# A change to a kernel

A Trainium2 kernel in Tile for eight cores. Each change is traced through the code before it is run; then its result is given, and at the end why.

## The inputs

From the reference program:

~~~python
kernel_name = 'mk_adj_preln_d1_adj_r2_ff9b28'
_drawn_inputs = setup_float32
def setup_float32(seed: int=0):
    np.random.seed(seed)
    _w = jnp.asarray
    def _rec_inputs():
        import jax
        import jax.numpy as jnp
        _gk = jax.random.key(0)
        x = -0.0005963 + 1.001 * jax.random.normal(jax.random.fold_in(_gk, 1), (2048, 256), jnp.float32)
        _w = (1.0 + jnp.arange(2048, dtype=jnp.float32)) ** (-0.5)
        _w = _w / _w.mean()
        _pij = jnp.clip(0.0078125 * _w[:, None] * _w[None, :], 0.0, 1.0)
        _a = jax.random.uniform(jax.random.fold_in(_gk, 2), (2048, 2048)) < _pij
        _af = _a.astype(jnp.float32)
        adj = _af
        return (x, adj)
    x, adj = _rec_inputs()
    def _L0_gnn_setup():
        import jax, jax.numpy as jnp
        import numpy as np
        N = 3072
        D_IN = 256
        D_OUT = 256
        DENSITY = 0.005
        key = jax.random.key(0)
        ks = jax.random.split(key, 12)
        x = jax.random.normal(ks[0], (N, D_IN), dtype=jnp.float32)
        adj_a = (jax.random.uniform(ks[1], (N, N)) < DENSITY).astype(jnp.float32)
        adj_b = (jax.random.uniform(ks[2], (N, N)) < DENSITY).astype(jnp.float32)
        W_sa = jax.random.normal(ks[3], (D_IN, D_OUT), dtype=jnp.float32) * (1.414 / np.sqrt(D_IN + D_OUT))
        a_sa = jax.random.normal(ks[4], (1, 2 * D_OUT), dtype=jnp.float32) * (1.414 / np.sqrt(1 + 2 * D_OUT))
        stdv = 1.0 / np.sqrt(D_OUT)
        W_gcnb = jax.random.uniform(ks[5], (D_IN, D_OUT), minval=-stdv, maxval=stdv, dtype=jnp.float32)
        b_gcnb = jax.random.uniform(ks[6], (D_OUT,), minval=-stdv, maxval=stdv, dtype=jnp.float32)
        s = 1.0 / np.sqrt(2 * D_IN)
        Wa = jax.random.uniform(ks[7], (1, 2 * D_IN), minval=-s, maxval=s, dtype=jnp.float32)
        ba = jax.random.uniform(ks[8], (1,), minval=-s, maxval=s, dtype=jnp.float32)
        Wb = jax.random.uniform(ks[9], (1, 2 * D_IN), minval=-s, maxval=s, dtype=jnp.float32)
        bb = jax.random.uniform(ks[10], (1,), minval=-s, maxval=s, dtype=jnp.float32)
        return {'x': x, 'adj_a': adj_a, 'adj_b': adj_b, 'W_sa': W_sa, 'a_sa': a_sa, 'W_gcnb': W_gcnb, 'b_gcnb': b_gcnb, 'Wa': Wa, 'ba': ba, 'Wb': Wb, 'bb': bb}
    _L0_gnn_all = _L0_gnn_setup()
    _L0_gnn_in = {k: v for k, v in _L0_gnn_all.items() if k in ('W_sa', 'a_sa', 'W_gcnb', 'b_gcnb', 'Wa', 'ba', 'Wb', 'bb')}
    del _L0_gnn_all
    return {'x': x, 'adj': adj, 'L0_gnn_W_sa': _L0_gnn_in['W_sa'], 'L0_gnn_a_sa': _L0_gnn_in['a_sa'], 'L0_gnn_W_gcnb': _L0_gnn_in['W_gcnb'], 'L0_gnn_b_gcnb': _L0_gnn_in['b_gcnb'], 'L0_gnn_Wa': _L0_gnn_in['Wa'], 'L0_gnn_ba': _L0_gnn_in['ba'], 'L0_gnn_Wb': _L0_gnn_in['Wb'], 'L0_gnn_bb': _L0_gnn_in['bb']}
def setup_float32(seed=0):
    import zlib
    import numpy as np
    out = dict(_drawn_inputs(seed))
    spreads = {}
    factors = {'L0_gnn_W_sa': 2.942, 'L0_gnn_a_sa': 8.0, 'L0_gnn_b_gcnb': 23.426, 'L0_gnn_Wa': 4.262}
    for name, (base, spread) in spreads.items():
        noise = np.random.default_rng([zlib.crc32(name.encode()), seed]).standard_normal(out[name].shape)
        drawn = base * np.exp(spread * noise) if base else spread * noise
        out[name] = jnp.asarray(drawn.astype(out[name].dtype))
    for name, factor in factors.items():
        out[name] = (out[name] * factor).astype(out[name].dtype)
    return out
def setup_inputs():
    return {k: jnp.asarray(v).astype(jnp.bfloat16) for k, v in setup_float32(0).items()}
~~~

## The kernel

This version passes the check below.

~~~python
from concourse import mybir
from concourse.masks import make_identity
from concourse.libnrt import logical_to_physical_core_id, PhysicalAddress, get_dma_mask_from_physical
F32 = mybir.dt.float32
BF = mybir.dt.bfloat16
F16 = mybir.dt.float16
OP = mybir.AluOpType
ACT = mybir.ActivationFunctionType
C8 = ("core_a", "core_b", "hbm")
def input_shard_spec():
    return {"x": (C8, None), "adj": (C8, None)}
def kernel(tc, ins, outs):
    nc = tc.nc
    x, adj, out = ins["x"], ins["adj"], outs[0]
    W_sa, a_sa, W_g, b_g = ins["L0_gnn_W_sa"], ins["L0_gnn_a_sa"], ins["L0_gnn_W_gcnb"], ins["L0_gnn_b_gcnb"]
    Wa, ba, Wb, bb = ins["L0_gnn_Wa"], ins["L0_gnn_ba"], ins["L0_gnn_Wb"], ins["L0_gnn_bb"]
    D = 256
    ET_ = mybir.EngineType
    with tc.sbuf_pool(name="sb", bufs=1) as p, tc.psum_pool(name="rot", bufs=4) as rp, \
            tc.psum_pool(name="acc", bufs=1) as accp, \
            tc.manual_schedule(engines={ET_.PE, ET_.DVE, ET_.Activation, ET_.Pool, ET_.SP}):
        xs = p.tile([128, 2, D], BF, name="xs")
        arow = p.tile([128, 512], BF, name="arow")
        rows = p.tile([128, 512 * 2], BF, name="rows")
        brow = p.tile([128, D + 2], BF, name="brow")
        nc.vector.memset(arow[:], 0.0)
        nc.gpsimd.memset(rows[:], 0.0)
        nc.vector.memset(brow[:], 0.0)
        wsa = p.tile([128, 2, D], BF, name="wsa")
        ad = [p.tile([128, 2, 512], BF, name="ad%d" % k) for k in range(4)]
        wg = p.tile([128, 2, D + 2], BF, name="wg")
        av = adj[:, :].rearrange("(t p) j -> p t j", p=128)
        def load_adj(eng, k):
            eng.dma_start(out=ad[k][:], in_=av[:, :, k * 512:(k + 1) * 512])
        nc.sync.dma_start(out=xs[:], in_=x[:, :].rearrange("(t p) d -> p t d", p=128))
        nc.scalar.dma_start(out=wsa[:], in_=W_sa[:, :].rearrange("(k p) d -> p k d", p=128))
        nc.sync.dma_start(out=arow[0:1, :], in_=a_sa[:, :])
        load_adj(nc.scalar, 0)
        nc.sync.dma_start(out=rows[0:1, 0:512], in_=Wa[:, :])
        nc.sync.dma_start(out=rows[0:1, 512:1024], in_=Wb[:, :])
        nc.sync.dma_start(out=brow[0:1, 0:D], in_=b_g[:].unsqueeze(0))
        nc.sync.dma_start(out=wg[:, :, 0:D], in_=W_g[:, :].rearrange("(k p) d -> p k d", p=128))
        load_adj(nc.sync, 1)
        load_adj(nc.sync, 2)
        load_adj(nc.sync, 3)
        bab = p.tile([128, 2], BF, name="bab")
        nc.sync.dma_start(out=bab[:, 0:1], in_=ba[:].unsqueeze(0).to_broadcast([128, 1]))
        nc.sync.dma_start(out=bab[:, 1:2], in_=bb[:].unsqueeze(0).to_broadcast([128, 1]))
        epst = p.tile([128, 1], F32, name="epst")
        nc.vector.memset(epst[:], 1e-5)
        sq = p.tile([128, 4], F32, name="sq")
        nc.scalar.activation(sq[:, 2:3], epst[:], ACT.Sqrt)
        ones = p.tile([128, 256], BF, name="ones")
        nc.vector.memset(ones[:], 1.0)
        ident = p.tile([128, 128], BF, name="ident")
        make_identity(nc, ident[:])
        lneps = p.tile([128, 1], F32, name="lneps")
        nc.vector.memset(lneps[:], -11.512925464970229)
        oall = p.tile([128, 2, 8, 256], BF, name="oall")
        gall = [p.tile([128, 8, D + 2], BF, name="gall%d" % t) for t in range(2)]
        wall = [p.tile([128, 8, D + 2], BF, name="wall%d" % t) for t in range(2)]
        srall = p.tile([128, 8, 2], F32, name="srall")
        y = p.tile([128, 2, D], BF, name="y")
        gw = [p.tile([128, D + 2], BF, name="gw%d" % t) for t in range(2)]
        hw = [p.tile([128, D + 2], BF, name="hw%d" % t) for t in range(2)]
        PA = [accp.tile([128, D + 2], F32, name="PA%d" % i) for i in range(2)]
        EH = [accp.tile([128, D + 2], F32, name="EH%d" % i) for i in range(2)]
        def bank(shape, dt, name):
            return rp.tile(shape, dt, name=name, tag="rot")
        def warm(n):
            for _ in range(n):
                nc.tensor.matmul(EH[0][:, 0:256], ones[:, 0:128], ones[:], start=True, stop=True)
        with tc.collective(replica_groups=[list(range(8))], shared_outs=[srall[:], gall[0][:], gall[1][:], wall[0][:], wall[1][:], oall[:]], sems=10) as cc:
            s = cc.sems
            def gather(dst, src, sem):
                inc = cc.remote_dma_broadcast_einops(dst[:], src[:], remote_sem=sem, repeat="R p f -> S p R f")
                cc.wait_inc(sem, inc, acquire=[dst[:]])
            xh = p.tile([128, 2, D], F32, name="xh")
            nc.gpsimd.tensor_scalar_add(xh[:], xs[:], 0.5)
            st = p.tile([128, 2, 6], F32, name="st")
            mv = p.tile([128, 2, 2], F32, name="mv")
            rstd = p.tile([128, 2], F32, name="rstd")
            g = p.tile([128, 2, D], BF, name="g")
            h = [p.tile([128, D], BF, name="h%d" % t) for t in range(2)]
            nc.vector.bn_stats(st[:, 0, :], xs[:, 0, :])
            nc.vector.bn_aggr(mv[:, 0, :], st[:, 0, :])
            nc.scalar.activation(sq[:, 0:1], mv[:, 0, 1:2], ACT.Sqrt, bias=epst[:])
            nc.vector.bn_stats(st[:, 1, :], xs[:, 1, :])
            nc.vector.tensor_scalar(g[:, 0, :], xs[:, 0, :], mv[:, 0, 0:1], 0.0, op0=OP.subtract, op1=OP.max)
            nc.vector.reciprocal(rstd[:, 0:1], sq[:, 0:1])
            nc.vector.bn_aggr(mv[:, 1, :], st[:, 1, :])
            nc.vector.tensor_scalar_mul(h[0][:], g[:, 0, :], rstd[:, 0:1])
            warm(10)
            pac = EH[1][:, 16:20].rearrange("p (k s) -> p k s", k=2)
            for ko in range(2):
                for s_ in range(2):
                    nc.tensor.matmul(pac[:, ko, s_:s_ + 1], arow[:, s_ * 256 + ko * 128:s_ * 256 + (ko + 1) * 128], ones[:, 0:1], start=True, stop=True)
            acol = p.tile([128, 2, 2], BF, name="acol")
            nc.scalar.copy(acol[:], pac)
            wsaT = p.tile([128, 2, D], BF, name="wsaT")
            pw = bank([128, 2, D], BF, "pw")
            for k in range(2):
                for ko in range(2):
                    nc.tensor.transpose(pw[:, ko, k * 128:(k + 1) * 128], wsa[:, k, ko * 128:(ko + 1) * 128], ident[:])
            nc.scalar.activation(sq[:, 1:2], mv[:, 1, 1:2], ACT.Sqrt, bias=epst[:])
            nc.scalar.activation(sq[:, 3:4], sq[:, 2:3], ACT.Exp)
            nc.vector.tensor_scalar(g[:, 1, :], xs[:, 1, :], mv[:, 1, 0:1], 0.0, op0=OP.subtract, op1=OP.max)
            nc.vector.tensor_copy(wsaT[:], pw[:])
            nc.vector.reciprocal(rstd[:, 1:2], sq[:, 1:2])
            adT = p.tile([128, 2, 8, 256], BF, name="adT")
            Q = p.tile([128, 2, 8, 256], BF, name="Q")
            pts = {}
            def adj_t(k, rs=(0, 1)):
                pt = pts[k] if k in pts else bank([128, 2, 2, 256], BF, "pt")
                for r in rs:
                    for t in range(2):
                        for ih in range(2):
                            c = (r * 2 + t) * 128
                            nc.tensor.transpose(pt[:, t, r, ih * 128:(ih + 1) * 128], ad[k][:, ih, c:c + 128], ident[:])
                pts[k] = pt
            def adj_evac(k, on_act):
                sl = adT[:, :, 2 * k:2 * k + 2, :]
                (nc.scalar.copy if on_act else nc.vector.tensor_copy)(sl, pts[k][:])
            def adj_mask(k):
                nc.vector.tensor_scalar(Q[:, :, 2 * k:2 * k + 2, :], adT[:, :, 2 * k:2 * k + 2, :], 0.0, None, op0=OP.not_equal)
            hT = p.tile([128, 2, 256], BF, name="hT")
            wc = p.tile([128, 2, 4], BF, name="wc")
            pwl = EH[1][:, 0:4].rearrange("p (k s) -> p k s", k=2)
            pg = EH[1][:, 8:16]
            pgv = pg.rearrange("p (n h k) -> p h k n", n=2, h=2)
            prow = EH[0][:, 0:8].rearrange("p (t n) -> p t n", t=2)
            def h_transpose(t):
                ph = bank([128, 2, 128], BF, "ph")
                for k in range(2):
                    nc.tensor.transpose(ph[:, k, :], h[t][:, k * 128:(k + 1) * 128], ident[:])
                return ph
            warm(2)
            ph0 = h_transpose(0)
            nc.vector.tensor_copy(hT[:, :, 0:128], ph0[:])
            nc.vector.tensor_scalar_mul(h[1][:], g[:, 1, :], rstd[:, 1:2])
            for n, base in enumerate((0, 512)):
                for q in range(4):
                    nc.tensor.matmul(pg[:, n * 4 + q:n * 4 + q + 1], rows[:, base + q * 128:base + (q + 1) * 128], ones[:, 0:1], start=True, stop=True)
            for k in range(2):
                for ko in range(2):
                    nc.tensor.matmul(pwl[:, k, :], wsaT[:, ko, k * 128:(k + 1) * 128], acol[:, ko, :], start=(ko == 0), stop=(ko == 1))
            for ih in range(2):
                nc.tensor.matmul(PA[ih][:], ones[:, 0:128], brow[:], start=True, stop=False)
            nc.vector.tensor_copy(wg[:, :, D:D + 2], pgv[:, 0])
            nc.vector.tensor_copy(wc[:, :, 2:4], pgv[:, 1])
            nc.vector.tensor_copy(wc[:, :, 0:2], pwl)
            wl = p.tile([128, 2, 128], BF, name="wl")
            nc.vector.tensor_copy(wl[:], wc[:, :, 0:1].to_broadcast([128, 2, 128]))
            ph1 = h_transpose(1)
            nc.vector.tensor_copy(hT[:, :, 128:256], ph1[:])
            pgw = []
            def g_part(t):
                t_ = bank([128, D + 2], F32, "pgw%d" % t)
                for k in range(2):
                    nc.tensor.matmul(t_[:], hT[:, k, t * 128:(t + 1) * 128], wg[:, k, :], start=(k == 0), stop=(k == 1))
                nc.scalar.copy(gw[t][:], t_[:])
            g_part(0)
            adj_t(0, (0,))
            for t in range(2):
                for k in range(2):
                    nc.tensor.matmul(prow[:, t, :], hT[:, k, t * 128:(t + 1) * 128], wc[:, k, :], start=(t == 0 and k == 0), stop=(t == 1 and k == 1))
            psl = EH[1][:, 0:256]
            for k in range(2):
                nc.tensor.matmul(psl, wl[:, k, :], hT[:, k, :], start=(k == 0), stop=(k == 1))
            adj_t(0, (1,))
            sr = p.tile([128, 2], F32, name="sr")
            nc.vector.tensor_copy(sr[:], prow[:, :, 1])
            own = p.tile([128, 2, 4], F32, name="own")
            nc.vector.tensor_copy(own[:], prow)
            fb = p.tile([128, 2], BF, name="fb")
            nc.scalar.activation(fb[:], sr[:], ACT.Exp, scale=-0.01)
            adj_evac(0, True)
            g_part(1)
            adj_t(1)
            SL = p.tile([128, 256], F16, name="SL")
            nc.vector.tensor_copy(SL[:], psl)
            gather(srall, sr, s[5])
            gather(gall[0], gw[0], s[6])
            gather(gall[1], gw[1], s[7])
            ff = p.tile([128, 2], F32, name="ff")
            nc.gpsimd.tensor_copy(ff[:], fb[:])
            for t in range(2):
                nc.gpsimd.tensor_copy(hw[t][:, D:D + 2], fb[:, t:t + 1].to_broadcast([128, 2]))
            M = p.tile([128, 2, 8, 256], F16, name="M")
            X = p.tile([128, 2, 8, 256], BF, name="X")
            ET = p.tile([128, 2, 8, 256], BF, name="ET")
            def m_part(t, rs):
                for r in rs:
                    nc.vector.tensor_scalar(M[:, t, r, :], SL[:], srall[:, r, t:t + 1], 0.0, op0=OP.add, op1=OP.max)
            def x_part(t, rs):
                gs = slice(rs[0], rs[-1] + 1)
                nc.scalar.activation(X[:, t, gs, :], M[:, t, gs, :], ACT.Exp, scale=-0.99)
            def tt_part(eng, t, rs):
                gs = slice(rs[0], rs[-1] + 1)
                eng.tensor_tensor(ET[:, t, gs, :], X[:, t, gs, :], Q[:, t, gs, :], op=OP.mult)
            def a_part(t, rs, stop=False):
                for r in rs:
                    for ih in range(2):
                        nc.tensor.matmul(PA[ih][:], adT[:, t, r, ih * 128:(ih + 1) * 128], gall[t][:, r, :],
                                         start=False, stop=(stop and r == rs[-1]))
            def e_part(ih, t, rs, start=False, stop=False):
                for r in rs:
                    nc.tensor.matmul(EH[ih][:], ET[:, t, r, ih * 128:(ih + 1) * 128], wall[t][:, r, :],
                                     start=(start and r == rs[0]), stop=(stop and r == rs[-1]))
            G0, G1 = range(0, 4), range(4, 8)
            adj_t(2)
            phw = bank([128, 2, D], F32, "phw")
            for t in range(2):
                for k in range(2):
                    nc.tensor.matmul(phw[:, t, :], hT[:, k, t * 128:(t + 1) * 128], wsa[:, k, :], start=(t == 0 and k == 0), stop=(t == 1 and k == 1))
            adj_t(3)
            adj_evac(2, True)
            m_part(0, G0)
            adj_evac(1, False)
            for t in range(2):
                nc.scalar.activation(hw[t][:, 0:D], phw[:, t, :], ACT.Copy, scale=ff[:, t:t + 1])
            for t in range(2):
                nc.gpsimd.tensor_tensor(own[:, t, 2:4], own[:, t, 2:4], bab[:], op=OP.add)
            gather(wall[0], hw[0], s[8])
            gather(wall[1], hw[1], s[9])
            x_part(0, G0)
            m_part(0, G1)
            x_part(0, G1)
            adj_mask(0)
            adj_mask(1)
            adj_evac(3, True)
            tt_part(nc.gpsimd, 0, G0)
            m_part(1, G0)
            x_part(1, G0)
            m_part(1, G1)
            x_part(1, G1)
            adj_mask(2)
            adj_mask(3)
            tt_part(nc.gpsimd, 0, range(4, 6))
            eps = p.tile([128, 2], F32, name="eps")
            nc.scalar.activation(eps[:], own[:, :, 0], ACT.Exp, scale=0.01, bias=lneps[:])
            a_part(0, range(6))
            a_part(1, range(6))
            a_part(0, range(6, 8))
            a_part(1, range(6, 8), stop=True)
            e_part(0, 0, G0, start=True)
            tt_part(nc.vector, 0, range(6, 8))
            gl = p.tile([128, 2, 2], F32, name="gl")
            gt = p.tile([128, 2, 2], F32, name="gt")
            gate = p.tile([128, 2, 2], F32, name="gate")
            z1 = p.tile([128, 2, D], F32, name="z1")
            tt_part(nc.vector, 1, G0)
            for ih in range(2):
                nc.vector.tensor_tensor(gl[:, ih, :], PA[ih][:, D:D + 2], own[:, ih, 2:4], op=OP.add)
            nc.scalar.activation(gt[:], gl[:], ACT.Tanh, scale=0.5)
            tt_part(nc.vector, 1, G1)
            nc.vector.tensor_scalar(gate[:], gt[:], 0.5, 0.5, op0=OP.mult, op1=OP.add)
            for ih in range(2):
                nc.scalar.activation(z1[:, ih, :], PA[ih][:, 0:D], ACT.Copy, scale=gate[:, ih, 1:2])
            rga = p.tile([128, 2], F32, name="rga")
            nc.vector.tensor_scalar_max(rga[:], gate[:, :, 0], 1e-20)
            nc.vector.reciprocal(rga[:], rga[:])
            e_part(0, 0, G1)
            e_part(0, 1, G0)
            e_part(0, 1, G1, stop=True)
            e_part(1, 0, G0, start=True)
            e_part(1, 0, G1)
            e_part(1, 1, G0)
            e_part(1, 1, G1, stop=True)
            den = p.tile([128, 2, 2], F32, name="den")
            z = p.tile([128, 2, D], F32, name="z")
            th = p.tile([128, 2, D], F32, name="th")
            def den_part(ih):
                nc.vector.tensor_scalar(den[:, ih, 0:1], EH[ih][:, D:D + 1], eps[:, ih:ih + 1], rga[:, ih:ih + 1], op0=OP.add, op1=OP.mult)
                nc.vector.reciprocal(den[:, ih, 1:2], den[:, ih, 0:1])
            def z_part(ih):
                nc.vector.scalar_tensor_tensor(z[:, ih, :], EH[ih][:, 0:D], den[:, ih, 1:2], z1[:, ih, :], op0=OP.mult, op1=OP.add)
                nc.scalar.activation(th[:, ih, :], z[:, ih, :], ACT.Tanh, scale=0.5)
            def y_part(ih):
                nc.vector.scalar_tensor_tensor(y[:, ih, :], th[:, ih, :], 0.5, xh[:, ih, :], op0=OP.mult, op1=OP.add)
            den_part(0)
            z_part(0)
            y_part(0)
            den_part(1)
            z_part(1)
            y_part(1)
            ov = out[:, :].rearrange("(r t p) d -> p t r d", r=8, t=2)
            for ih in range(2):
                nc.scalar.dma_start(out=ov[:, ih, 0], in_=y[:, ih])
            pieces = [(0, 0, 64, nc.sync), (0, 64, 128, nc.scalar), (1, 0, 32, nc.sync), (1, 32, 96, nc.scalar), (1, 96, 128, nc.sync)]
            for arm in tc.SwitchCoreId([ET_.Pool, ET_.SP, ET_.Activation], n=128):
                rank = arm.logical % 8
                phys = [logical_to_physical_core_id(arm.logical - rank + r, arm.node_id_4, trn_type="TRN2") for r in range(8)]
                dst = PhysicalAddress.from_phys(phys[0], node_id=arm.node_id_4)
                for n, (ih, p0, p1, eng) in enumerate(pieces):
                    if rank:
                        cc.remote_dma(oall[p0:p1, ih, rank], y[p0:p1, ih], remote_sem=s[n], pid=dst.pnc, routing_id=dst.rid,
                                      dma_engine_mask=get_dma_mask_from_physical(arm.pa.phys, phys[0]))
                    else:
                        tot = sum(bin(get_dma_mask_from_physical(q, phys[0])).count("1") for q in phys[1:])
                        cc.wait_inc(s[n], tot, acquire=[oall[p0:p1, ih]])
                        eng.dma_start(out=ov[p0:p1, ih, 1:8], in_=oall[p0:p1, ih, 1:8])
~~~

## The check

Each version is built for the chip and then run in the instruction-level simulator with its race detector on. The run must end, and the outputs must be finite and agree with the reference within bounds. A version can fail by a data race, a semaphore race, a deadlock, NaN or inf, wrong values, a read of memory that it has not written, or a refusal by the build. The simulator fills memory that was never written with NaN and refuses most reads of bytes that still belong to an earlier tile. Tile gives a tile its slot at its first write; tiles of one tag take their slots in the order in which the code first writes them, while other ready work may be reordered; a deadlock over slots is found when the kernel is built. The race detector takes semaphore waits and drains, with what follows from them, as order. Queue order serves between TensorE's matmuls and transposes, except in the row-tile case below; on another engine it does not order a compute instruction's write after an earlier compute instruction's read, whatever the distance. It also counts as data races, when nothing orders them, two engines on one PSUM bank and 32-partition quadrant, reads included; two matmuls from different row tiles of one tiling mode into one bank and quadrant; and two Pool instructions in which different Q7 cores both read or both write the same 16 partitions, the cores being counted from each operand's start partition. A wait on an engine's compute instruction covers its earlier compute instructions. Most reads of SBUF or PSUM bytes last written under another tensor's name are refused, padding included.

## Change 1, to the kernel above

~~~diff
--- before.py
+++ after.py
@@ -122,7 +122,7 @@
                 sl = adT[:, :, 2 * k:2 * k + 2, :]
                 (nc.scalar.copy if on_act else nc.vector.tensor_copy)(sl, pts[k][:])
             def adj_mask(k):
-                nc.vector.tensor_scalar(Q[:, :, 2 * k:2 * k + 2, :], adT[:, :, 2 * k:2 * k + 2, :], 0.0, None, op0=OP.not_equal)
+                nc.vector.tensor_scalar(Q[:, :, 2 * k:2 * k + 4, :], adT[:, :, 2 * k:2 * k + 4, :], 0.0, None, op0=OP.not_equal)
             hT = p.tile([128, 2, 256], BF, name="hT")
             wc = p.tile([128, 2, 4], BF, name="wc")
             pwl = EH[1][:, 0:4].rearrange("p (k s) -> p k s", k=2)
@@ -217,25 +217,23 @@
             adj_evac(2, True)
             m_part(0, G0)
             adj_evac(1, False)
-            for t in range(2):
-                nc.scalar.activation(hw[t][:, 0:D], phw[:, t, :], ACT.Copy, scale=ff[:, t:t + 1])
+            adj_mask(0)
+            m_part(0, G1)
+            nc.scalar.activation(hw[0][:, 0:D], phw[:, 0, :], ACT.Copy, scale=ff[:, 0:1])
+            x_part(0, G0)
+            nc.scalar.activation(hw[1][:, 0:D], phw[:, 1, :], ACT.Copy, scale=ff[:, 1:2])
+            x_part(0, G1)
             for t in range(2):
                 nc.gpsimd.tensor_tensor(own[:, t, 2:4], own[:, t, 2:4], bab[:], op=OP.add)
-            gather(wall[0], hw[0], s[8])
-            gather(wall[1], hw[1], s[9])
-            x_part(0, G0)
-            m_part(0, G1)
-            x_part(0, G1)
-            adj_mask(0)
-            adj_mask(1)
-            adj_evac(3, True)
+            gather(wall[0], hw[0], s[7])
+            gather(wall[1], hw[1], s[8])
             tt_part(nc.gpsimd, 0, G0)
+            adj_evac(3, False)
             m_part(1, G0)
             x_part(1, G0)
             m_part(1, G1)
             x_part(1, G1)
             adj_mask(2)
-            adj_mask(3)
             tt_part(nc.gpsimd, 0, range(4, 6))
             eps = p.tile([128, 2], F32, name="eps")
             nc.scalar.activation(eps[:], own[:, :, 0], ACT.Exp, scale=0.01, bias=lneps[:])
@@ -285,8 +283,6 @@
             z_part(1)
             y_part(1)
             ov = out[:, :].rearrange("(r t p) d -> p t r d", r=8, t=2)
-            for ih in range(2):
-                nc.scalar.dma_start(out=ov[:, ih, 0], in_=y[:, ih])
             pieces = [(0, 0, 64, nc.sync), (0, 64, 128, nc.scalar), (1, 0, 32, nc.sync), (1, 32, 96, nc.scalar), (1, 96, 128, nc.sync)]
             for arm in tc.SwitchCoreId([ET_.Pool, ET_.SP, ET_.Activation], n=128):
                 rank = arm.logical % 8
@@ -300,3 +296,5 @@
                         tot = sum(bin(get_dma_mask_from_physical(q, phys[0])).count("1") for q in phys[1:])
                         cc.wait_inc(s[n], tot, acquire=[oall[p0:p1, ih]])
                         eng.dma_start(out=ov[p0:p1, ih, 1:8], in_=oall[p0:p1, ih, 1:8])
+            for ih in range(2):
+                nc.gpsimd.dma_start(out=ov[:, ih, 0], in_=y[:, ih])
~~~

### Trace

**Step 1. The hunks, in order.**
- Hunk 1: `adj_mask(k)` now spans `2 * k:2 * k + 4` of `Q` and `adT`, four r-indices in place of two.
- Hunk 2a: `adj_mask(0)` and `m_part(0, G1)` move ahead of the `hw` copies on VectorE. The two `hw` copies (ScalarE, from `phw`) now alternate with `x_part(0, G0)` and `x_part(0, G1)`.
- Hunk 2b: the gather of `wall[0]` goes from `s[8]` to `s[7]`, and that of `wall[1]` from `s[9]` to `s[8]`. `s[9]` falls out of use.
- Hunk 2c: `adj_evac(3, True)` becomes `adj_evac(3, False)`, so ScalarE's read of `pt` 3 becomes VectorE's, after the gpsimd `tt_part`. `adj_mask(1)` and `adj_mask(3)` go.
- Hunks 3 and 4: the DMA of `y` to `ov[:, ih, 0]` moves from ScalarE before the switch to `nc.gpsimd` after it.

**Step 2. Does the wider mask stay in range and cover everything?** The calls are `adj_mask(0)`, slice 0:4, and `adj_mask(2)`, slice 4:8. The middle dimension of `Q` and `adT` is 8, so both fit, and together they fill 0..7. The shape per call is [128, 2, 4, 256] on both sides, BF in SBUF, with an immediate 0.0. That is the same instruction form with a larger count. The removed calls 1 and 3 would have covered 2:4 and 6:8, now inside the remaining two.

**Step 3. Is `adT` written before each mask?** Mask 0 needs `adT` 0:4. `adj_evac(0, True)` writes 0:2 and `adj_evac(1, False)`, written just before `adj_mask(0)`, writes 2:4. Mask 2 needs 4:8. `adj_evac(2, True)` writes 4:6 and `adj_evac(3, False)` writes 6:8; both stand above it in the text. Tile tracks the accesses and supplies the waits. `tt_part(nc.gpsimd, 0, G0)` reads `Q` 0:4 after mask 0, and `range(4, 6)` comes after mask 2. Covered.

**Step 4. Can the "rot" slots lock up?** First writes go `pw`, `ph0`, `ph1`, `pgw0`, `pt0`, `pgw1`, `pt1`, `pt2`, `phw`, `pt3`, over 4 slots. Hence `pt0` takes `pw`'s slot, `pgw1` takes `ph0`'s, `pt1` takes `ph1`'s, `pt2` takes `pgw0`'s, `phw` takes `pt0`'s and `pt3` takes `pgw1`'s. `phw` needs only `adj_evac(0, True)` and `pt3` only the copy of `gw[1]`, both earlier on ScalarE. No later tile waits for `phw` or `pt3`, so reading them later blocks no allocation. No cycle through slots.

**Step 5. Does the interleaving on ScalarE and VectorE close a wait cycle across cores?** ScalarE's order is now `hw[0]` copy, `x_part(0, G0)`, `hw[1]` copy, `x_part(0, G1)`. `x_part(0, G0)` needs `M`, which needs `srall`, which needs each peer's `sr` broadcast. That send takes its data from `prow`, before any of this. So `hw[1]` now leaves only after `srall` has come in, but nothing that sends `srall` waits for `hw[1]`. `adj_evac(3, False)` after `m_part(0, G1)` likewise waits, of what peers send, only on `srall`. The matmuls of `a_part` for r = 6, 7 wait for it, and no peer's `srall` waits on those. No cycle.

**Step 6. Do the engines share a PSUM bank?** `phw` has its own tile and is read by ScalarE only. `pt` 3 is read by VectorE only, after TensorE's transposes. Each rot tile is padded to a bank, so VectorE's read of `pt` 3 and ScalarE's read of `phw` fall in different banks. That closes it.

**Step 7. What uses each semaphore now?** `gather(srall, sr, s[5])`, `gather(gall[0], gw[0], s[6])`, `gather(gall[1], gw[1], s[7])`, `gather(wall[0], hw[0], s[7])`, `gather(wall[1], hw[1], s[8])`. Output pieces take `s[n]` for n = 0..4, which stay apart. `s[8]` has one user. `s[7]` has two: `gall[1]` and `wall[0]`. Each call makes `inc = cc.remote_dma_broadcast_einops(...)` and then `cc.wait_inc(sem, inc, acquire=[dst[:]])`.

**Step 8. Can the wait for `gall[1]` be met by increments of `wall[0]`?** Say `inc` counts the contributions of 8 senders at i each, so the first wait on `s[7]` is for 8i and the second, if counted on, for 16i. Take cores A, B and C. `hw[0]` at A is built from `phw`, `ff` and `hT`, all local. The least ordered reading is that A may send `wall[0]` as soon as these are ready. At B, `s[7]` can then hold seven shares of `gall[1]`, with C's missing, plus A's share of `wall[0]`: 7i + i = 8i. The wait passes, and `acquire=[gall[1]]` releases `a_part(1, ...)` to read a row r that C has not delivered.

**Step 9. Would a wait on the sending side close this?** Take the strongest reading: A's `wall[0]` send stands behind A's own wait for `gall[1]`. That wait says all eight senders' `gall[1]` data landed at A. It says nothing of C's write into B, a different destination. Nothing printed carries B's receipt back to A: no barrier stands between the two gathers, and `srall` and `gall[0]` use other semaphores and earlier sends. So A's `wall[0]` increment at B stays unordered with B's wait for `gall[1]`. The Trainium skill's DMA page describes the local form of the same fault: two DMAs in flight on one semaphore let the later one's early completions fill the earlier one's count, and it asks for one semaphore per in-flight slot. In the code before, `s[8]` kept `wall[0]` apart.

**Step 10. Is `s[8]` for `wall[1]` a second fault?** Its only increments come from `hw[1]` broadcasts, and its only wait is for `wall[1]`. Sound.

**Step 11. Is the moved output DMA ordered and legal?** `y[:, ih]` is SBUF, BF, to a BF-shaped `out` slice; the queue is Pool, and no PSUM is involved. It writes r = 0, the rank 0 arm writes 1:8, so the DRAM bytes are disjoint. `y` is only read by this DMA and the remote sends. It stays inside the collective block. `y` is final after `y_part(1)`. Nothing wrong here.

**Step 12. Weighing.** The mask, the evacuation, the slots and the output DMA all close. The shared `s[7]` does not: a wait for `gall[1]` can be met by `wall[0]` increments from a core that runs ahead, and no line orders the two. A stale read of `gall[1]` could follow on some schedules, but the ambiguous wait exists on every schedule and would be met first, at the semaphore check. The forecast is a semaphore race on `s[7]`.

Verdict before the run: it fails with a semaphore race (chance of passing: 5 in 100).

### Result

The version failed with a semaphore race.

~~~text
concourse.bass_interp.WorkerRaceCondition: Worker process crashed during simulation: 1 (exit code 1), 2 (exit code 1), 4 (exit code 1), 8 (exit code 1)
Worker 1 raised bass_rust.SemaphoreRace: PE (I-1342) waits for semaphore $108 collective_7_88 >= 16, which can be met by core 5 (I-285) (incremented it to 2), core 5 (I-334) (incremented it to 4), core 0 (I-285) (incremented it to 6), core 0 (I-334) (incremented it to 8), core 6 (I-285) (incremented it to 10), core 6 (I-334) (incremented it to 12), core 2 (I-285) (incremented it to 14), core 2 (I-334) (incremented it to 16) and also by core 3 (I-285) (incremented it to 18), core 4 (I-285) (incremented it to 20), core 3 (I-334) (incremented it to 22), core 4 (I-334) (incremented it to 24), core [cut]
(The other workers' errors are in this exception's `raised`, and on stderr.)
~~~

## Trying a fix

Steps 7 to 9 found it: `collective_7` is `s[7]`, shared by `gall[1]` and `wall[0]`. Worker 1's PE wait for 16 is met by I-285 and I-334 of cores 5, 0, 6 and 2 alone. `wall[0]` needs its own semaphore; unused `s[9]` also leaves `wall[1]` on `s[8]`.

~~~diff
--- before.py
+++ after.py
@@ -226,5 +226,5 @@
             for t in range(2):
                 nc.gpsimd.tensor_tensor(own[:, t, 2:4], own[:, t, 2:4], bab[:], op=OP.add)
-            gather(wall[0], hw[0], s[7])
+            gather(wall[0], hw[0], s[9])
             gather(wall[1], hw[1], s[8])
             tt_part(nc.gpsimd, 0, G0)
~~~

Each gather then has one semaphore with one broadcast per core, so 16 increments mean all eight shares of that buffer. `sems=10` already includes `s[9]`, and the output pieces use only `s[0]` to `s[4]`. The remaining risk is a second fault hidden by the first, in the wider masks, the moved ScalarE and VectorE reads, or the Pool output DMA after the switch. The waits and slots of all three close in the code, so a pass is likely. Chance of passing: 91 in 100.

The patched version passed the check.

The check passes with `wall[0]` on its own semaphore, so nothing in the rest of change 1 fails it, though no hunk was tested alone; the patched version was not run on a chip. The patch cures the fault: every gather again has its own count, and no order is added. It gives up only the change's saving of one semaphore slot, as `s[9]` is back in use. No other printed gather shares a slot.

## Why change 1 failed

The rule: a wait for at least a count races when another core's increment that it does not count is ordered neither after the wait nor after the increments that it does count. Either order would make the reuse of `s[7]` safe, and here a core's `wall[0]` push has neither: nothing orders it behind another core's `gall[1]` push, or behind the receiver's wait. `cc.wait_inc` as written here executes nothing and holds no engine; this core's later reads and writes of the acquired buffer wait for the count. Before the change `gall[1]` and `wall[0]` counted on `s[7]` and `s[8]`, so a fast core's later push could not fill the earlier count.

On a chip this can do harm (not run): the message's own order lets TensorE multiply rows not yet delivered. The Trainium skill's DMA page reports stale data on trn2 from two DMAs in flight sharing one semaphore, and asks for one semaphore per in-flight slot.

The trace in hindsight. The forecast was right, and by the real cause. Steps 7 to 9 decided it, and they hold. Step 8's example, seven shares plus one, gives 8i, which is 16 with i = 2; the message shows another mix, four cores with two shares each. Step 9 granted a send held behind the sender's own wait; `cc.wait_inc` does not even hold it, so the conclusion stands more strongly. Step 4's slot order recounts correctly: ten first writes over four slots. The patched version keeps the edits weighed in steps 2 to 6 and 11 and passes, which settles their doubts for the check.

To carry over. When a change renumbers the semaphores of gathers, list every user of each slot, and ask whether a fast core's later push can fill the count that a slow core's earlier push should fill. Sharing a slot is sound where the later pushes from every core are ordered after the receiver's wait, or after all the pushes that it counts.
